# A change to a kernel

A Trainium2 kernel in Tile. Each change is traced through the code before it is run; then its result is given, and at the end why.

## The inputs

The reference program's inputs, by name, type and shape:

~~~text
L0_attn_hidden_states: float32 [16, 512, 256]
L0_attn_W_in: float32 [256, 1024]
L0_attn_conv_w: float32 [4, 512]
L0_attn_conv_b: float32 [512]
L0_attn_W_x: float32 [512, 48]
L0_attn_W_dt: float32 [16, 512]
L0_attn_b_dt: float32 [512]
L0_attn_A_log: float32 [512, 16]
L0_attn_D: float32 [512]
L0_attn_W_out: float32 [512, 256]
L0_ffn_w_gate: float32 [704, 256]
L0_ffn_w_up: float32 [704, 256]
L0_ffn_w_down: float32 [256, 704]
L1_attn_Wq: float32 [256, 256]
L1_attn_bq: float32 [256]
L1_attn_Wk: float32 [256, 256]
L1_attn_bk: float32 [256]
L1_attn_Wv: float32 [256, 256]
L1_attn_bv: float32 [256]
L1_attn_Wo: float32 [256, 256]
L1_attn_bo: float32 [256]
L1_ffn_base_w: float32 [256, 256]
L1_ffn_base_b: float32 [256]
L1_ffn_lora_A: float32 [256, 8]
L1_ffn_lora_B: float32 [8, 8, 256]
L1_ffn_router_w: float32 [8, 256]
L1_ffn_router_b: float32 [8]
~~~

## The kernel

This version passes the check below. Parts that the changes do not touch are left out, as marked.

~~~python
from contextlib import ExitStack
import concourse.bass as bass
import concourse.tile as tile
from concourse import mybir
from concourse._compat import with_exitstack
from concourse.masks import make_identity
F32 = mybir.dt.float32
BF16 = mybir.dt.bfloat16
AF = mybir.ActivationFunctionType
ALU = mybir.AluOpType
AX = mybir.AxisListType
PSUM = bass.MemoryType.PSUM
P = 128
NB, SEQ, D = 16, 512, 256
NC4 = SEQ // P
KD = D // P
DFF = 704
KF = 6
BLK = 16
DI = 512
NDC = DI // P
NS = 16
DTR = 16
DCONV = 4
NH, HD = 16, 16
NE, NR = 8, 8
NX = NE * NR + 1
EPS = 1e-5
MASKED = -1e30
@with_exitstack
def macaron_kernel(
    ctx: ExitStack,
    tc: tile.TileContext,
# ... lines 34 to 61 left out
):
    nc = tc.nc
    const = ctx.enter_context(tc.tile_pool(name="const", bufs=1))
    lnp = ctx.enter_context(tc.tile_pool(name="ln", bufs=2))
    ident = const.tile([P, P], F32, name="ident")
    make_identity(nc, ident)
    ones = const.tile([1, P], F32, name="ones")
    nc.gpsimd.memset(ones, 1.0)
    eps = const.tile([P, 1], F32, name="eps")
    nc.gpsimd.memset(eps, EPS)
    xs = []
    for b in range(NB):
        xb = const.tile([P, NC4, D], F32, name=f"x{b}", tag=f"x{b}")
        xs.append(xb)
    def load_x(b):
        nc.sync.dma_start(out=xs[b], in_=hidden[b].rearrange("(c p) d -> p c d", p=P))
    def store_x(b):
        nc.sync.dma_start(out=out[b].rearrange("(c p) d -> p c d", p=P), in_=xs[b])
    def layernorm(b):
        x = xs[b]
        st = lnp.tile([P, NC4, 6], F32, name="st", tag="st")
        mv = lnp.tile([P, NC4, 2], F32, name="mv", tag="mv")
        for c in range(NC4):
            nc.vector.bn_stats(out=st[:, c, :], in_=x[:, c, :])
            nc.vector.bn_aggr(out=mv[:, c, :], in_=st[:, c, :])
        sd = lnp.tile([P, NC4], F32, name="sd", tag="sd")
        nc.scalar.activation(sd, mv[:, :, 1], AF.Sqrt, bias=eps)
        rs = lnp.tile([P, NC4], F32, name="rs", tag="rs")
        nc.vector.reciprocal(rs, sd)
        xh = lnp.tile([P, NC4, D], F32, name="xh", tag="xh")
        for c in range(NC4):
            nc.vector.tensor_scalar(
                xh[:, c, :], x[:, c, :], mv[:, c, 0:1], rs[:, c : c + 1],
                op0=ALU.subtract, op1=ALU.mult,
            )
        return xh
    def transpose_seq(xh, dst, psum_pool, tag):
        for k in range(KD):
            pt = psum_pool.tile([P, SEQ], F32, name="pt", tag=tag)
            for c in range(NC4):
                nc.tensor.transpose(
                    pt[:, c * P : (c + 1) * P], xh[:, c, k * P : (k + 1) * P], ident
                )
            nc.scalar.copy(dst[:, k, :], pt)
    def quantise(pool, src, dst, n):
# ... lines 107 to 109 left out
        sc = pool.tile([P, nb], F32, name="sc", tag="q_sc")
# ... lines 111 to 114 left out
        ri = pool.tile([P, nb], F32, name="ri", tag="q_ri")
        nc.vector.reciprocal(ri, sc)
        sg = pool.tile([P, n], F32, name="sg", tag="q_sg")
# ... lines 118 to 122 left out
        v = pool.tile([P, n], F32, name="v", tag="q_v")
# ... lines 124 to 128 left out
        hi = pool.tile([P, n], F32, name="hi", tag="q_hi")
        lo = pool.tile([P, n], F32, name="lo", tag="q_lo")
# ... lines 131 to 137 left out
        nc.gpsimd.tensor_tensor(dst, hi, sg, op=ALU.mult)
    def ffn_weights(wpool):
        wgT = wpool.tile([P, KD, DFF], F32, name="wgT")
        wuT = wpool.tile([P, KD, DFF], F32, name="wuT")
        wdT = wpool.tile([P, KF, D], F32, name="wdT")
        with tc.tile_pool(name="wq", bufs=1) as wq, tc.tile_pool(
            name="wq_ps", bufs=2, space=PSUM
        ) as wps:
            nfull = DFF // P
            rest = DFF - nfull * P
            for src, dst in ((w_gate, wgT), (w_up, wuT)):
                raw = wq.tile([P, KF, D], F32, name="raw", tag="raw", bufs=2)
                nc.vector.memset(raw[:, nfull, :], 0.0)
                nc.sync.dma_start(
                    out=raw[:, :nfull, :],
                    in_=src[: nfull * P, :].rearrange("(c p) k -> p c k", p=P),
                )
                nc.sync.dma_start(out=raw[:rest, nfull, :], in_=src[nfull * P :, :])
                q = wq.tile([P, KF, D], F32, name="q", tag="q", bufs=2)
                quantise(
                    wq, raw.rearrange("p c k -> p (c k)"),
                    q.rearrange("p c k -> p (c k)"), KF * D,
                )
                for k in range(KD):
                    for c0, c1 in ((0, 4), (4, KF)):
                        pt = wps.tile([P, 4, P], F32, name="pt", tag="pt")
                        for c in range(c0, c1):
                            nc.tensor.transpose(
                                pt[:, c - c0, :], q[:, c, k * P : (k + 1) * P], ident
                            )
                        w = min(c1 * P, DFF) - c0 * P
                        nc.scalar.copy(
                            dst[:, k, c0 * P : c0 * P + w],
                            pt.rearrange("p c f -> p (c f)")[:, :w],
                        )
            raw = wq.tile([P, KD, DFF], F32, name="rawd", tag="raw", bufs=2)
            nc.sync.dma_start(out=raw, in_=w_down.rearrange("(c p) k -> p c k", p=P))
            q = wq.tile([P, KD, DFF], F32, name="qd", tag="q", bufs=2)
            quantise(
                wq, raw.rearrange("p c k -> p (c k)"),
                q.rearrange("p c k -> p (c k)"), KD * DFF,
            )
            for f in range(KF):
                fw = min(P, DFF - f * P)
                pt = wps.tile([P, 4, P], F32, name="pt", tag="pt")
                for c in range(KD):
                    nc.tensor.transpose(
                        pt[:fw, c, :], q[:, c, f * P : f * P + fw], ident
                    )
                nc.scalar.copy(
                    wdT[:fw, f, :].rearrange("p (c m) -> p c m", c=KD), pt[:fw, :KD, :]
                )
        return wgT, wuT, wdT
    def ffn_phase(weights, first):
        wgT, wuT, wdT = weights
        HF = DFF // 2
        with tc.tile_pool(name="f", bufs=2) as fp, tc.tile_pool(
            name="f_ps", bufs=2, space=PSUM
        ) as ps:
            xTs, hqs = {}, {}
            def part_x(b):
                xh = layernorm(b)
                xq = fp.tile([P, NC4, D], F32, name="xq", tag="xq")
                quantise(
                    fp, xh.rearrange("p c d -> p (c d)"),
                    xq.rearrange("p c d -> p (c d)"), NC4 * D,
                )
                xT = fp.tile([P, KD, SEQ], F32, name="xT", tag="xT")
                transpose_seq(xq, xT, ps, "tr")
                xTs[b] = xT
            def part_h(b, pair):
                xT = xTs[b]
                h = fp.tile([P, 2, DFF], F32, name="h", tag="h")
                for j in range(2):
                    c = pair * 2 + j
                    for half in range(2):
                        cols = slice(half * HF, (half + 1) * HF)
                        g = ps.tile([P, HF], F32, name="g", tag="g")
                        u = ps.tile([P, HF], F32, name="u", tag="u")
# ... lines 217 to 222 left out
                        sl = fp.tile([P, HF], F32, name="sl", tag="sl", bufs=3)
                        nc.scalar.activation(sl, g, AF.Silu)
                        nc.vector.tensor_tensor(h[:, j, cols], sl, u, op=ALU.mult)
                hq = fp.tile([P, 2, DFF], F32, name="hq", tag="hq")
# ... lines 227 to 231 left out
            def part_o(b, pair):
                hq = hqs.pop((b, pair))
                for j in range(2):
                    c = pair * 2 + j
                    hT = fp.tile([P, KF, P], F32, name="hT", tag="hT")
                    for f0, f1 in ((0, 4), (4, KF)):
                        pt = ps.tile([P, 4, P], F32, name="pt", tag="tr")
                        for f in range(f0, f1):
                            fw = min(P, DFF - f * P)
                            nc.tensor.transpose(
                                pt[:fw, f - f0, :], hq[:, j, f * P : f * P + fw], ident
                            )
                        if f1 == KF:
                            nc.scalar.copy(hT[:, 4, :], pt[:, 0, :])
                            nc.scalar.copy(hT[:64, 5, :], pt[:64, 1, :])
                        else:
                            nc.scalar.copy(hT[:, f0:f1, :], pt)
                    o = ps.tile([P, D], F32, name="o", tag="o")
                    for f in range(KF):
                        fw = min(P, DFF - f * P)
                        nc.tensor.matmul(
                            o, lhsT=hT[:fw, f, :], rhs=wdT[:fw, f, :],
                            start=(f == 0), stop=(f == KF - 1),
                        )
                    xc = xs[b][:, c, :]
                    nc.vector.scalar_tensor_tensor(
                        xc, o, 0.5, xc, op0=ALU.mult, op1=ALU.add
                    )
# ... lines 260 to 276 left out
    def mamba_phase():
        with tc.tile_pool(name="mw", bufs=1) as mw, tc.tile_pool(
            name="m1", bufs=1
        ) as m1, tc.tile_pool(name="m2", bufs=2) as m2, tc.tile_pool(
            name="m_y", bufs=1, space=PSUM
        ) as ps_y, tc.tile_pool(name="m_bc", bufs=1, space=PSUM) as ps_bc, tc.tile_pool(
            name="m_ps", bufs=2, space=PSUM
        ) as ps:
            w_in = mw.tile([P, KD, 2 * DI], F32, name="w_in")
            nc.sync.dma_start(out=w_in, in_=W_in.rearrange("(k p) f -> p k f", p=P))
            PW = 80
            w_x = mw.tile([P, NDC, PW], F32, name="w_x")
# ... lines 289 to 295 left out
            w_dt = mw.tile([DTR, DI], F32, name="w_dt")
            nc.sync.dma_start(out=w_dt, in_=W_dt)
            w_out = mw.tile([P, NDC, D], F32, name="w_out")
            nc.sync.dma_start(out=w_out, in_=W_out.rearrange("(c p) f -> p c f", p=P))
            cw = mw.tile([P, NDC, DCONV], F32, name="cw")
            nc.sync.dma_start(out=cw, in_=conv_wT.rearrange("(c p) k -> p c k", p=P))
            a_neg = mw.tile([P, NDC, NS], F32, name="a_neg")
# ... lines 303 to 306 left out
            for name, src in (("cb", conv_b), ("bdt", b_dt), ("dsk", D_skip)):
                t = mw.tile([P, NDC], F32, name=name)
# ... lines 309 to 311 left out
            def in_proj(xT, f):
                p = ps.tile([P, SEQ], F32, name="p", tag="mm")
                for k in range(KD):
                    nc.tensor.matmul(
                        p, lhsT=w_in[:, k, f * P : (f + 1) * P], rhs=xT[:, k, :],
                        start=(k == 0), stop=(k == KD - 1),
                    )
                return p
            def prepare(b):
                xh = layernorm(b)
                yield
                xT = m1.tile([P, KD, SEQ], F32, name="xT", tag="xT")
                transpose_seq(xh, xT, ps, "mm")
                yield
                u = m2.tile([P, NDC, SEQ], F32, name="u", tag="u")
                for c in range(NDC):
                    xp = m1.tile([P, SEQ + DCONV - 1], F32, name="xp", tag="xp", bufs=2)
# ... lines 329 to 344 left out
                pp = ps.tile([PW, SEQ], F32, name="pp", tag="mm")
# ... lines 346 to 350 left out
                proj = m2.tile([PW, SEQ], F32, name="proj", tag="proj")
                nc.scalar.copy(proj, pp)
                yield
                dt = m2.tile([P, NDC, SEQ], F32, name="dt", tag="dt")
                dtu = m2.tile([P, NDC, SEQ], F32, name="dtu", tag="dtu")
                for c in range(NDC):
                    p = ps.tile([P, SEQ], F32, name="p", tag="mm")
# ... lines 358 to 369 left out
                for c in range(NDC):
                    e = dtu[:, c, :]
                    lg = m2.tile([P, SEQ], F32, name="lg", tag="da", bufs=4)
                    nc.scalar.activation(lg, e, AF.Ln, bias=1.0)
                    w1 = m1.tile([P, SEQ], F32, name="w1", tag="w1", bufs=2)
# ... lines 375 to 387 left out
            def gate(b):
                zs = m1.tile([P, NDC, SEQ], F32, name="zs", tag="zs")
                for c in range(NDC):
                    p = in_proj(state[b][0], NDC + c)
                    nc.scalar.activation(zs[:, c, :], p, AF.Silu)
                return zs
            def finish(b, zs, y):
# ... lines 395 to 403 left out
                for t in range(NC4):
                    o = ps.tile([P, SEQ], F32, name="o", tag="mm")
# ... lines 406 to 412 left out
            def row_to_all(proj, row, n, tag):
                p = ps_bc.tile([P, SEQ], F32, name=tag, tag=tag)
                nc.tensor.matmul(
                    p, lhsT=ident[row : row + NS, row + n : row + n + 1].to_broadcast([NS, P]),
                    rhs=proj[row : row + NS, :], start=True, stop=True,
                )
                return p
            for _ in prepare(0):
                pass
            for b in range(NB):
# ... lines 423 to 425 left out
                y = ps_y.tile([P, NDC, SEQ], F32, name="y", tag="y")
                for n in range(NS):
                    bp = row_to_all(proj, 32, n, "bp")
                    cp = row_to_all(proj, 64, n, "cp")
                    bs = m2.tile([P, SEQ], F32, name="bs", tag="bs")
                    nc.scalar.copy(bs, bp)
                    for half in range(2):
                        cs = slice(2 * half, 2 * half + 2)
                        bx = m2.tile([P, 2, SEQ], F32, name="bx", tag="bx")
# ... lines 435 to 438 left out
                        h = m2.tile([P, 2, SEQ], F32, name="h", tag="h")
                        for j in range(2):
                            c = 2 * half + j
                            da = m2.tile([P, SEQ], F32, name="da", tag="da", bufs=4)
# ... lines 443 to 460 left out
    def lora_weights(wpool):
        wb = wpool.tile([P, KD, D], F32, name="lw_base")
        nc.sync.dma_start(out=wb, in_=base_wT.rearrange("(k p) f -> p k f", p=P))
        wr = wpool.tile([P, KD, NE + NR], F32, name="lw_small")
        nc.sync.dma_start(
            out=wr[:, :, :NE], in_=router_wT.rearrange("(k p) f -> p k f", p=P)
        )
        nc.sync.dma_start(
            out=wr[:, :, NE:], in_=lora_A.rearrange("(k p) f -> p k f", p=P)
        )
        lb = wpool.tile([NX, D], F32, name="lw_B")
        nc.sync.dma_start(out=lb[: NE * NR, :], in_=lora_B.rearrange("e r d -> (e r) d"))
        nc.vector.tensor_scalar(
            lb[: NE * NR, :], lb[: NE * NR, :], 2.0, None, op0=ALU.mult
        )
        nc.sync.dma_start(out=lb[NE * NR :, :], in_=base_b.unsqueeze(0))
        br = wpool.tile([1, NE + NR], F32, name="lw_br")
        nc.vector.memset(br, 0.0)
        nc.sync.dma_start(out=br[:, :NE], in_=router_b.unsqueeze(0))
        return wb, wr, lb, br
    def lora_phase(weights, last):
        wb, wr, lb, br = weights
        with tc.tile_pool(name="l", bufs=2) as lp, tc.tile_pool(
            name="l_ps", bufs=2, space=PSUM
        ) as ps:
            def part_g(b):
                xh = layernorm(b)
                xT = lp.tile([P, KD, SEQ], F32, name="xT", tag="xT")
                transpose_seq(xh, xT, ps, "tr")
                sm = ps.tile([P, NC4, NE + NR], F32, name="sm", tag="sm")
                for c in range(NC4):
                    for k in range(KD):
                        nc.tensor.matmul(
                            sm[:, c, :], lhsT=xT[:, k, c * P : (c + 1) * P],
                            rhs=wr[:, k, :], start=(k == 0), stop=False,
                        )
                    nc.tensor.matmul(sm[:, c, :], lhsT=ones, rhs=br, start=False, stop=True)
                s = lp.tile([P, NC4, NE + NR], F32, name="s", tag="s")
                nc.vector.tensor_copy(s, sm)
                lg, mid = s[:, :, :NE], s[:, :, NE:]
                mx = lp.tile([P, NC4], F32, name="mx", tag="mx")
                nc.vector.tensor_reduce(mx, lg, axis=AX.X, op=ALU.max)
                ex = lp.tile([P, NC4, NE], F32, name="ex", tag="ex")
                nc.vector.tensor_tensor(
                    ex, lg, mx.unsqueeze(2).to_broadcast([P, NC4, NE]), op=ALU.subtract
                )
                nc.scalar.activation(ex, ex, AF.Exp)
                nc.vector.tensor_reduce(mx, ex, axis=AX.X, op=ALU.add)
                nc.vector.reciprocal(mx, mx)
                gt = lp.tile([P, NC4, NE], BF16, name="gt", tag="gt")
                nc.vector.tensor_tensor(
                    gt, ex, mx.unsqueeze(2).to_broadcast([P, NC4, NE]), op=ALU.mult
                )
                cb = lp.tile([P, NC4, NX], F32, name="cb", tag="cb")
                nc.gpsimd.memset(cb[:, :, NE * NR :], 1.0)
                for c in range(NC4):
                    nc.vector.tensor_tensor(
                        cb[:, c, : NE * NR].rearrange("p (e r) -> p e r", e=NE),
                        gt[:, c, :].unsqueeze(2).to_broadcast([P, NE, NR]),
                        mid[:, c, :].unsqueeze(1).to_broadcast([P, NE, NR]), op=ALU.mult,
                    )
                return xT, cb
            def part_o(b, xT, cb):
                pt = ps.tile([NX, SEQ], F32, name="pt", tag="ct")
                for c in range(NC4):
                    nc.tensor.transpose(
                        pt[:, c * P : (c + 1) * P], cb[:, c, :], ident
                    )
                cT = lp.tile([NX, SEQ], F32, name="cT", tag="cT")
                nc.scalar.copy(cT, pt)
                for c in range(NC4):
                    o = ps.tile([P, D], F32, name="o", tag="o")
                    tok = slice(c * P, (c + 1) * P)
                    for k in range(KD):
                        nc.tensor.matmul(
                            o, lhsT=xT[:, k, tok], rhs=wb[:, k, :], start=(k == 0), stop=False
                        )
                    nc.tensor.matmul(o, lhsT=cT[:, tok], rhs=lb, start=False, stop=True)
                    xc = xs[b][:, c, :]
                    nc.vector.scalar_tensor_tensor(
                        xc, o, 0.5, xc, op0=ALU.mult, op1=ALU.add
                    )
                if last:
                    store_x(b)
            made = part_g(0)
            for b in range(NB):
                cur = made
                if b + 1 < NB:
                    made = part_g(b + 1)
                part_o(b, *cur)
    def attn_phase():
        with tc.tile_pool(name="aw", bufs=1) as aw, tc.tile_pool(
            name="a", bufs=2
        ) as ap, tc.tile_pool(name="a_ps", bufs=2, space=PSUM) as ps:
            wqk, bqk = [], []
            for name, w, bias in (("q", Wq, bq), ("k", Wk, bk)):
                t = aw.tile([P, KD, NH, 32], F32, name=f"w{name}")
                nc.vector.memset(t, 0.0)
                for k in range(KD):
                    nc.sync.dma_start(
                        out=t[:, k, :, :HD],
                        in_=w[k * P : (k + 1) * P, :].rearrange("p (h e) -> p h e", e=HD),
                    )
                bt = aw.tile([P, NH // 4], F32, name=f"b{name}")
                nc.vector.memset(bt, 0.0)
                src = bias.rearrange("(j i e) -> i e j", i=4, e=HD)
                for i in range(4):
                    nc.sync.dma_start(out=bt[32 * i : 32 * i + HD, :], in_=src[i])
                wqk.append(t.rearrange("p k h e -> p k (h e)"))
                bqk.append(bt)
            nc.vector.tensor_scalar(bqk[0], bqk[0], 0.25, None, op0=ALU.mult)
            wvo = []
            for name, w in (("v", Wv), ("o", Wo)):
                t = aw.tile([P, KD, D], F32, name=f"w{name}")
                nc.sync.dma_start(out=t, in_=w.rearrange("(k p) f -> p k f", p=P))
                wvo.append(t)
            brow = aw.tile([1, 2, D], F32, name="brow")
            nc.sync.dma_start(out=brow[:, 0, :], in_=bv.unsqueeze(0))
            nc.sync.dma_start(out=brow[:, 1, :], in_=bo.unsqueeze(0))
            rel = aw.tile([P, SEQ], F32, name="rel")
            nc.gpsimd.iota(
                rel, pattern=[[1, SEQ]], base=P - SEQ, channel_multiplier=-1,
                allow_small_or_imprecise_dtypes=True,
            )
            band = aw.tile([P, NH, SEQ], F32, name="band")
            for h in range(NH):
                slope = 2.0 ** (-8.0 / NH * (h + 1))
                nc.vector.tensor_scalar(band[:, h, :], rel, slope, None, op0=ALU.mult)
                nc.gpsimd.affine_select(
                    out=band[:, h, :], in_=band[:, h, :], compare_op=ALU.is_ge,
                    fill=MASKED, base=SEQ - P, pattern=[[-1, SEQ]], channel_multiplier=1,
                )
            def project(b):
                xh = layernorm(b)
                xT = ap.tile([P, KD, SEQ], F32, name="xT", tag="xT")
                transpose_seq(xh, xT, ps, "mm")
                yield
                qk = []
                for i, scale in ((0, 0.25), (1, 1.0)):
                    t = ap.tile([P, NH // 4, SEQ], F32, name="qk", tag=f"qk{i}")
                    for j in range(NH // 4):
                        p = ps.tile([P, SEQ], F32, name="p", tag="mm")
                        for k in range(KD):
                            nc.tensor.matmul(
                                p, lhsT=wqk[i][:, k, j * P : (j + 1) * P], rhs=xT[:, k, :],
                                start=(k == 0), stop=(k == KD - 1),
                            )
                        nc.scalar.activation(
                            t[:, j, :], p, AF.Identity, bias=bqk[i][:, j : j + 1], scale=scale
                        )
                        yield
                    qk.append(t)
                v = ap.tile([P, NC4, D], F32, name="v", tag="v")
                for c in range(NC4):
                    p = ps.tile([P, SEQ], F32, name="p", tag="mm")
                    for k in range(KD):
                        nc.tensor.matmul(
                            p[:, :D], lhsT=xT[:, k, c * P : (c + 1) * P], rhs=wvo[0][:, k, :],
                            start=(k == 0), stop=False,
                        )
                    nc.tensor.matmul(
                        p[:, :D], lhsT=ones, rhs=brow[:, 0, :], start=False, stop=True
                    )
                    nc.scalar.copy(v[:, c, :], p[:, :D])
                    yield
                made[b] = (qk[0], qk[1], v)
            made = {}
            def score(b, t, h):
                q, k, _ = made[b]
                ln = (t + 1) * P
                r0 = 32 * (h % 4)
                s = ps.tile([P, SEQ], F32, name="s", tag="s")
                nc.tensor.matmul(
                    s[:, :ln], lhsT=q[r0 : r0 + HD, h // 4, t * P : (t + 1) * P],
                    rhs=k[r0 : r0 + HD, h // 4, :ln], start=True, stop=True,
                )
                neg = ap.tile([P, SEQ], F32, name="neg", tag="neg", bufs=3)
                nm = ap.tile([P, 1], F32, name="nm", tag="nm", bufs=4)
                nc.vector.tensor_tensor_reduce(
                    out=neg[:, :ln], in0=s[:, :ln], in1=band[:, h, SEQ - ln :],
                    scale=-1.0, scalar=-MASKED, op0=ALU.add, op1=ALU.min, accum_out=nm,
                )
                return neg, nm
            def weigh(t, h, neg, nm, sums):
                ln = (t + 1) * P
                e = ap.tile([P, SEQ], F32, name="e", tag="e", bufs=3)
                nc.scalar.activation(
                    e[:, :ln], neg[:, :ln], AF.Exp, bias=nm, scale=-1.0,
                    accum_out=sums[:, h : h + 1],
                )
                pt = ps.tile([P, SEQ], F32, name="pt", tag="pt")
                for c in range(t + 1):
                    nc.tensor.transpose(
                        pt[:, c * P : (c + 1) * P], e[:, c * P : (c + 1) * P], ident
                    )
                eT = ap.tile([P, SEQ], F32, name="eT", tag="eT", bufs=3)
                if h % 2:
                    nc.scalar.copy(eT[:, :ln], pt[:, :ln])
                else:
                    nc.vector.tensor_copy(eT[:, :ln], pt[:, :ln])
                return eT
            def apply(b, t, h, eT, o):
                v = made[b][2]
                cols = slice(h * HD, (h + 1) * HD)
                for c in range(t + 1):
                    nc.tensor.matmul(
                        o[:, cols], lhsT=eT[:, c * P : (c + 1) * P], rhs=v[:, c, cols],
                        start=(c == 0), stop=(c == t),
                    )
            def close(b, t, sums, o):
                ri = ap.tile([P, NH], F32, name="ri", tag="ri")
                nc.vector.reciprocal(ri, sums)
                os = ap.tile([P, NH, HD], F32, name="os", tag="os")
                nc.vector.tensor_tensor(
                    os, o.rearrange("p (h e) -> p h e", e=HD),
                    ri.unsqueeze(2).to_broadcast([P, NH, HD]), op=ALU.mult,
                )
                of = os.rearrange("p h e -> p (h e)")
                p = ps.tile([P, SEQ], F32, name="p", tag="mm")
                for k in range(KD):
                    nc.tensor.transpose(
                        p[:, k * P : (k + 1) * P], of[:, k * P : (k + 1) * P], ident
                    )
                oT = ap.tile([P, D], F32, name="oT", tag="oT")
                nc.scalar.copy(oT, p[:, :D])
                r = ps.tile([P, SEQ], F32, name="r", tag="mm")
                for k in range(KD):
                    nc.tensor.matmul(
                        r[:, :D], lhsT=oT[:, k * P : (k + 1) * P], rhs=wvo[1][:, k, :],
                        start=(k == 0), stop=False,
                    )
                nc.tensor.matmul(r[:, :D], lhsT=ones, rhs=brow[:, 1, :], start=False, stop=True)
                xc = xs[b][:, t, :]
                nc.vector.tensor_tensor(xc, xc, r[:, :D], op=ALU.add)
            for _ in project(0):
                pass
            scored, weighed, closing = [], [], []
            def step_apply():
                b, t, h, eT, sums, o = weighed.pop(0)
                apply(b, t, h, eT, o)
                if h == NH - 1:
                    close(b, t, sums, o)
            def step_weigh():
                b, t, h, neg, nm, sums, o = scored.pop(0)
                weighed.append((b, t, h, weigh(t, h, neg, nm, sums), sums, o))
            for b in range(NB):
                ahead = project(b + 1) if b + 1 < NB else iter(())
                for t in range(NC4):
                    sums = ap.tile([P, NH], F32, name="sums", tag="sums", bufs=3)
                    o = ps.tile([P, D], F32, name="o", tag="o")
                    for h in range(NH):
                        scored.append((b, t, h, *score(b, t, h), sums, o))
                        if len(scored) > 1:
                            step_weigh()
                        if len(weighed) > 1:
                            step_apply()
                        if h % 4 == 1:
                            next(ahead, None)
                while scored:
                    step_weigh()
                while weighed:
                    step_apply()
                for _ in ahead:
                    pass
                del made[b]
    with tc.tile_pool(name="fw", bufs=1) as fw:
        weights = ffn_weights(fw)
        ffn_phase(weights, True)
        mamba_phase()
        ffn_phase(weights, False)
    lw = ctx.enter_context(tc.tile_pool(name="lw", bufs=1))
    weights = lora_weights(lw)
    lora_phase(weights, False)
    attn_phase()
    lora_phase(weights, True)
_INS = [
    "L0_attn_hidden_states",
# ... lines 738 to 764 left out
_TRANSPOSED = {"L0_attn_conv_w", "L1_ffn_base_w", "L1_ffn_router_w"}
_OUTS = [((NB, SEQ, D), "float32")]
def kernel(**inputs):
    import numpy as _np
    import concourse.bacc as _bacc
    import concourse.tile as _tile
    from concourse import mybir as _mybir
    from concourse.bass_utils import run_bass_kernel_spmd as _run
    nc = _bacc.Bacc("TRN2", target_bir_lowering=False, num_devices=1)
    arrays, args = {}, []
    for name in _INS:
        a = _np.asarray(inputs[name])
        a = _np.ascontiguousarray(a.T if name in _TRANSPOSED else a)
        arrays[f"in_{name}_dram"] = a
        args.append(
            nc.dram_tensor(
                f"in_{name}_dram", a.shape, _mybir.dt.from_np(a.dtype), kind="ExternalInput"
            ).ap()
        )
    for i, (shape, dtype) in enumerate(_OUTS):
        dt = _mybir.dt.from_np(_np.dtype(dtype))
        args.append(nc.dram_tensor(f"out_{i}_dram", shape, dt, kind="ExternalOutput").ap())
    with _tile.TileContext(nc) as tc:
        macaron_kernel(tc, *args)
    r = _run(nc, [arrays], core_ids=[0])
    got = tuple(r.results[0][f"out_{i}_dram"] for i in range(len(_OUTS)))
    return got[0]
~~~

## The check

Each version is built for the chip and then run in the instruction-level simulator with its race detector on. The run must end, and the outputs must be finite and agree with the reference within bounds. A version can fail by a data race, a semaphore race, a deadlock, NaN or inf, wrong values, a read of memory that it has not written, or a refusal by the build. The simulator fills memory that was never written with NaN and refuses most reads of bytes that still belong to an earlier tile. Tile gives a tile its slot at its first write; tiles of one tag take their slots in the order in which the code first writes them, while other ready work may be reordered; a deadlock over slots is found when the kernel is built.

## Change 1, to the kernel above

~~~diff
--- before.py
+++ after.py
@@ -549,11 +549,19 @@
                     made = part_g(b + 1)
                 part_o(b, *cur)
     def attn_phase():
+        RS, RM = HD, HD + 1
+        NJ = NH // 4
+        HV = HD + 1
+        VW = NH * HV + 16
+        EOFF = (0, 512, 896, 1152)
+        EW = 1280
         with tc.tile_pool(name="aw", bufs=1) as aw, tc.tile_pool(
             name="a", bufs=2
-        ) as ap, tc.tile_pool(name="a_ps", bufs=2, space=PSUM) as ps:
-            wqk, bqk = [], []
-            for name, w, bias in (("q", Wq, bq), ("k", Wk, bk)):
+        ) as ap, tc.tile_pool(name="a_s", bufs=3, space=PSUM) as ps_s, tc.tile_pool(
+            name="a_ps", bufs=2, space=PSUM
+        ) as ps:
+            wqk = []
+            for name, w in (("q", Wq), ("k", Wk)):
                 t = aw.tile([P, KD, NH, 32], F32, name=f"w{name}")
                 nc.vector.memset(t, 0.0)
                 for k in range(KD):
@@ -561,168 +569,288 @@
                         out=t[:, k, :, :HD],
                         in_=w[k * P : (k + 1) * P, :].rearrange("p (h e) -> p h e", e=HD),
                     )
-                bt = aw.tile([P, NH // 4], F32, name=f"b{name}")
-                nc.vector.memset(bt, 0.0)
-                src = bias.rearrange("(j i e) -> i e j", i=4, e=HD)
-                for i in range(4):
-                    nc.sync.dma_start(out=bt[32 * i : 32 * i + HD, :], in_=src[i])
                 wqk.append(t.rearrange("p k h e -> p k (h e)"))
-                bqk.append(bt)
-            nc.vector.tensor_scalar(bqk[0], bqk[0], 0.25, None, op0=ALU.mult)
             wvo = []
             for name, w in (("v", Wv), ("o", Wo)):
                 t = aw.tile([P, KD, D], F32, name=f"w{name}")
                 nc.sync.dma_start(out=t, in_=w.rearrange("(k p) f -> p k f", p=P))
                 wvo.append(t)
-            brow = aw.tile([1, 2, D], F32, name="brow")
-            nc.sync.dma_start(out=brow[:, 0, :], in_=bv.unsqueeze(0))
-            nc.sync.dma_start(out=brow[:, 1, :], in_=bo.unsqueeze(0))
-            rel = aw.tile([P, SEQ], F32, name="rel")
+            bvb = aw.tile([P, D], F32, name="bvb")
+            nc.sync.dma_start(out=bvb, in_=bv.unsqueeze(0).to_broadcast([P, D]))
+            bob = aw.tile([P, D], F32, name="bob")
+            nc.sync.dma_start(out=bob, in_=bo.unsqueeze(0).to_broadcast([P, D]))
+            bq_t = aw.tile([P, NJ], F32, name="bq_t")
+            nc.vector.memset(bq_t, 0.0)
+            bk_t = aw.tile([P, NJ], F32, name="bk_t")
+            nc.vector.memset(bk_t, 0.0)
+            for bt, bias in ((bq_t, bq), (bk_t, bk)):
+                src = bias.rearrange("(j i e) -> i e j", i=4, e=HD)
+                for i in range(4):
+                    nc.sync.dma_start(out=bt[32 * i : 32 * i + HD, :], in_=src[i])
+            nc.vector.tensor_scalar(bq_t, bq_t, 0.25, None, op0=ALU.mult)
+            prow = aw.tile([P, 1], F32, name="prow")
+            for i in range(4):
+                nc.gpsimd.iota(
+                    prow[32 * i : 32 * i + 32, :], pattern=[[0, 1]], base=0,
+                    channel_multiplier=1, allow_small_or_imprecise_dtypes=True,
+                )
+            is_s = aw.tile([P, 1], F32, name="is_s")
+            nc.vector.tensor_scalar(is_s, prow, float(RS), None, op0=ALU.is_equal)
+            neg_m = aw.tile([P, 1], F32, name="neg_m")
+            nc.vector.tensor_scalar(
+                neg_m, prow, float(RM), -1.0, op0=ALU.is_equal, op1=ALU.mult
+            )
+            nc.vector.tensor_scalar(bq_t, bq_t, is_s, None, op0=ALU.add)
+            slope = aw.tile([P, NJ], F32, name="slope")
+            for h in range(NH):
+                i, j = h % 4, h // 4
+                nc.vector.memset(
+                    slope[32 * i : 32 * i + 32, j : j + 1], 2.0 ** (-8.0 / NH * (h + 1))
+                )
+            nc.vector.tensor_scalar(slope, slope, is_s, None, op0=ALU.mult)
+            nc.vector.tensor_scalar(bk_t, bk_t, neg_m, None, op0=ALU.add)
+            pos = aw.tile([P, SEQ], F32, name="pos")
             nc.gpsimd.iota(
-                rel, pattern=[[1, SEQ]], base=P - SEQ, channel_multiplier=-1,
+                pos, pattern=[[1, SEQ]], base=0, channel_multiplier=0,
                 allow_small_or_imprecise_dtypes=True,
             )
-            band = aw.tile([P, NH, SEQ], F32, name="band")
-            for h in range(NH):
-                slope = 2.0 ** (-8.0 / NH * (h + 1))
-                nc.vector.tensor_scalar(band[:, h, :], rel, slope, None, op0=ALU.mult)
-                nc.gpsimd.affine_select(
-                    out=band[:, h, :], in_=band[:, h, :], compare_op=ALU.is_ge,
-                    fill=MASKED, base=SEQ - P, pattern=[[-1, SEQ]], channel_multiplier=1,
-                )
+            kadd = aw.tile([P, NJ, SEQ], F32, name="kadd")
+            for j in range(NJ):
+                nc.vector.tensor_scalar(
+                    kadd[:, j, :], pos, slope[:, j : j + 1], bk_t[:, j : j + 1],
+                    op0=ALU.mult, op1=ALU.add,
+                )
+            id16 = aw.tile([P, P], BF16, name="id16")
+            nc.vector.tensor_copy(id16, ident)
+            mask = aw.tile([P, P], BF16, name="mask")
+            nc.vector.memset(mask, 0.0)
+            nc.gpsimd.affine_select(
+                out=mask, in_=mask, compare_op=ALU.is_ge, fill=MASKED, base=0,
+                pattern=[[-1, P]], channel_multiplier=1,
+            )
+            mxs, vas = [], []
+            for r in range(2):
+                mx = aw.tile([P, NC4, 4, 32], F32, name=f"mx{r}")
+                nc.gpsimd.memset(mx, 0.0)
+                mxs.append(mx)
+                va = aw.tile([P, NC4, VW], F32, name=f"va{r}")
+                nc.gpsimd.memset(va, 1.0)
+                vas.append(va)
+            qs, ks = {}, {}
             def project(b):
                 xh = layernorm(b)
+                nc.gpsimd.tensor_tensor(
+                    xs[b], xs[b], bob.unsqueeze(1).to_broadcast([P, NC4, D]), op=ALU.add
+                )
                 xT = ap.tile([P, KD, SEQ], F32, name="xT", tag="xT")
                 transpose_seq(xh, xT, ps, "mm")
                 yield
-                qk = []
-                for i, scale in ((0, 0.25), (1, 1.0)):
-                    t = ap.tile([P, NH // 4, SEQ], F32, name="qk", tag=f"qk{i}")
-                    for j in range(NH // 4):
-                        p = ps.tile([P, SEQ], F32, name="p", tag="mm")
+                for half in range(2):
+                    p = ps.tile([P, 2, D], F32, name="p", tag="mm")
+                    for c in range(2):
+                        t = 2 * half + c
                         for k in range(KD):
                             nc.tensor.matmul(
-                                p, lhsT=wqk[i][:, k, j * P : (j + 1) * P], rhs=xT[:, k, :],
-                                start=(k == 0), stop=(k == KD - 1),
+                                p[:, c, :], lhsT=xT[:, k, t * P : (t + 1) * P],
+                                rhs=wvo[0][:, k, :], start=(k == 0), stop=(k == KD - 1),
                             )
-                        nc.scalar.activation(
-                            t[:, j, :], p, AF.Identity, bias=bqk[i][:, j : j + 1], scale=scale
-                        )
-                        yield
-                    qk.append(t)
-                v = ap.tile([P, NC4, D], F32, name="v", tag="v")
-                for c in range(NC4):
+                    dst = vas[b % 2][:, 2 * half : 2 * half + 2, : NH * HV]
+                    nc.vector.tensor_tensor(
+                        dst.rearrange("p c (h e) -> p c h e", e=HV)[:, :, :, :HD],
+                        p.rearrange("p c (h e) -> p c h e", e=HD),
+                        bvb.rearrange("p (h e) -> p h e", e=HD).unsqueeze(1).to_broadcast(
+                            [P, 2, NH, HD]
+                        ),
+                        op=ALU.add,
+                    )
+                    yield
+                for j in range(NJ):
+                    cols = slice(j * P, (j + 1) * P)
                     p = ps.tile([P, SEQ], F32, name="p", tag="mm")
                     for k in range(KD):
                         nc.tensor.matmul(
-                            p[:, :D], lhsT=xT[:, k, c * P : (c + 1) * P], rhs=wvo[0][:, k, :],
-                            start=(k == 0), stop=False,
-                        )
-                    nc.tensor.matmul(
-                        p[:, :D], lhsT=ones, rhs=brow[:, 0, :], start=False, stop=True
-                    )
-                    nc.scalar.copy(v[:, c, :], p[:, :D])
+                            p, lhsT=wqk[0][:, k, cols], rhs=xT[:, k, :],
+                            start=(k == 0), stop=(k == KD - 1),
+                        )
+                    q = ap.tile([P, SEQ], F32, name="q", tag="q", bufs=6)
+                    nc.scalar.activation(
+                        q, p, AF.Identity, bias=bq_t[:, j : j + 1], scale=0.25
+                    )
+                    qs[b, j] = q
                     yield
-                made[b] = (qk[0], qk[1], v)
-            made = {}
-            def score(b, t, h):
-                q, k, _ = made[b]
-                ln = (t + 1) * P
-                r0 = 32 * (h % 4)
-                s = ps.tile([P, SEQ], F32, name="s", tag="s")
-                nc.tensor.matmul(
-                    s[:, :ln], lhsT=q[r0 : r0 + HD, h // 4, t * P : (t + 1) * P],
-                    rhs=k[r0 : r0 + HD, h // 4, :ln], start=True, stop=True,
-                )
-                neg = ap.tile([P, SEQ], F32, name="neg", tag="neg", bufs=3)
-                nm = ap.tile([P, 1], F32, name="nm", tag="nm", bufs=4)
-                nc.vector.tensor_tensor_reduce(
-                    out=neg[:, :ln], in0=s[:, :ln], in1=band[:, h, SEQ - ln :],
-                    scale=-1.0, scalar=-MASKED, op0=ALU.add, op1=ALU.min, accum_out=nm,
-                )
-                return neg, nm
-            def weigh(t, h, neg, nm, sums):
-                ln = (t + 1) * P
-                e = ap.tile([P, SEQ], F32, name="e", tag="e", bufs=3)
+                    p = ps.tile([P, SEQ], F32, name="p", tag="mm")
+                    for k in range(KD):
+                        nc.tensor.matmul(
+                            p, lhsT=wqk[1][:, k, cols], rhs=xT[:, k, :],
+                            start=(k == 0), stop=(k == KD - 1),
+                        )
+                    kk = ap.tile([P, SEQ], F32, name="kk", tag="kk", bufs=6)
+                    nc.vector.tensor_tensor(kk, p, kadd[:, j, :], op=ALU.add)
+                    ks[b, j] = kk
+                    yield
+            def peak_step(b, j, part, pair):
+                q, k = qs[b, j], ks[b, j]
+                mx = mxs[(b * NJ + j) % 2]
+                s = ps_s.tile([P, 2, SEQ], F32, name="s", tag="s")
+                tiles = (((0, 0), (1, P)), ((2, 0),), ((3, 0),))[part]
+                for n, (t, off) in enumerate(tiles):
+                    ln = (t + 1) * P
+                    for i in range(2):
+                        r0 = 32 * (2 * pair + i)
+                        nc.tensor.matmul(
+                            s[:, i, off : off + ln],
+                            lhsT=q[r0 : r0 + HD + 1, t * P : (t + 1) * P],
+                            rhs=k[r0 : r0 + HD + 1, :ln],
+                            start=(n == 0), stop=False, skip_group_check=True,
+                        )
+                for i in range(2):
+                    for t, off in tiles:
+                        nc.tensor.matmul(
+                            s[:, i, off + t * P : off + (t + 1) * P], lhsT=id16, rhs=mask,
+                            start=False, stop=True, skip_group_check=True,
+                        )
+                for t, off in tiles:
+                    nc.vector.tensor_reduce(
+                        mx[:, t, 2 * pair : 2 * pair + 2, RM],
+                        s[:, :, off : off + (t + 1) * P], axis=AX.X, op=ALU.max,
+                    )
+            def peak_rows(b, j):
+                mx = mxs[(b * NJ + j) % 2]
+                p = ps.tile([P, SEQ], F32, name="p", tag="mm")
+                for t in range(NC4):
+                    nc.tensor.transpose(
+                        p[:, t * P : (t + 1) * P],
+                        mx[:, t, :, :].rearrange("p i e -> p (i e)"), ident,
+                    )
+                q = qs[b, j]
+                nc.vector.tensor_tensor(q, q, p, op=ALU.add)
+            def weigh_step(b, j, part, pair, eT):
+                q, k = qs[b, j], ks[b, j]
+                s = ps_s.tile([P, 2, SEQ], F32, name="s", tag="s")
+                chunks = ((0,), (1,), (2, 3))[part]
+                e0 = EOFF[chunks[0]]
+                for n, c in enumerate(chunks):
+                    off = EOFF[c] - e0
+                    w = SEQ - c * P
+                    for i in range(2):
+                        r0 = 32 * (2 * pair + i)
+                        nc.tensor.matmul(
+                            s[:, i, off : off + w],
+                            lhsT=k[r0 : r0 + HD + 2, c * P : (c + 1) * P],
+                            rhs=q[r0 : r0 + HD + 2, c * P :],
+                            start=(n == 0), stop=True, skip_group_check=True,
+                        )
+                w = 512 if part == 0 else 384
                 nc.scalar.activation(
-                    e[:, :ln], neg[:, :ln], AF.Exp, bias=nm, scale=-1.0,
-                    accum_out=sums[:, h : h + 1],
-                )
-                pt = ps.tile([P, SEQ], F32, name="pt", tag="pt")
-                for c in range(t + 1):
+                    eT[:, 2 * pair : 2 * pair + 2, e0 : e0 + w], s[:, :, :w], AF.Exp
+                )
+                if pair == 1:
+                    for c in chunks:
+                        blk = eT[:, :, EOFF[c] : EOFF[c] + P]
+                        nc.gpsimd.affine_select(
+                            out=blk, in_=blk, compare_op=ALU.is_ge, fill=0.0, base=0,
+                            pattern=[[0, 4], [1, P]], channel_multiplier=-1,
+                        )
+            def apply_part(b, j, eT, o, chunks):
+                va = vas[b % 2]
+                for c in chunks:
+                    for i in range(4):
+                        h = 4 * j + i
+                        nc.tensor.matmul(
+                            o[32 * i : 32 * i + 32, c * P :],
+                            lhsT=va[:, c, h * HV : h * HV + 32],
+                            rhs=eT[:, i, EOFF[c] : EOFF[c] + SEQ - c * P],
+                            start=(c == 0), stop=(c == NC4 - 1),
+                        )
+            def divide(j, o, os):
+                oT = ap.tile([P, SEQ], F32, name="oT", tag="oT")
+                nc.scalar.copy(oT, o)
+                yield
+                p = ps.tile([P, NC4, 4, 32], F32, name="p", tag="mm")
+                for t in range(NC4):
                     nc.tensor.transpose(
-                        pt[:, c * P : (c + 1) * P], e[:, c * P : (c + 1) * P], ident
-                    )
-                eT = ap.tile([P, SEQ], F32, name="eT", tag="eT", bufs=3)
-                if h % 2:
-                    nc.scalar.copy(eT[:, :ln], pt[:, :ln])
-                else:
-                    nc.vector.tensor_copy(eT[:, :ln], pt[:, :ln])
-                return eT
-            def apply(b, t, h, eT, o):
-                v = made[b][2]
-                cols = slice(h * HD, (h + 1) * HD)
-                for c in range(t + 1):
-                    nc.tensor.matmul(
-                        o[:, cols], lhsT=eT[:, c * P : (c + 1) * P], rhs=v[:, c, cols],
-                        start=(c == 0), stop=(c == t),
-                    )
-            def close(b, t, sums, o):
-                ri = ap.tile([P, NH], F32, name="ri", tag="ri")
-                nc.vector.reciprocal(ri, sums)
-                os = ap.tile([P, NH, HD], F32, name="os", tag="os")
+                        p[:, t, :, :].rearrange("p i e -> p (i e)"),
+                        oT[:, t * P : (t + 1) * P], ident,
+                    )
+                ri = ap.tile([P, NC4, 4], F32, name="ri", tag="ri")
+                nc.vector.reciprocal(ri, p[:, :, :, HD])
                 nc.vector.tensor_tensor(
-                    os, o.rearrange("p (h e) -> p h e", e=HD),
-                    ri.unsqueeze(2).to_broadcast([P, NH, HD]), op=ALU.mult,
-                )
-                of = os.rearrange("p h e -> p (h e)")
-                p = ps.tile([P, SEQ], F32, name="p", tag="mm")
+                    os[:, :, 64 * j : 64 * j + 64].rearrange("p t (i e) -> p t i e", e=HD),
+                    p[:, :, :, :HD],
+                    ri.unsqueeze(3).to_broadcast([P, NC4, 4, HD]), op=ALU.mult,
+                )
+                yield
+            def close(b, os):
+                oT = ap.tile([P, KD, SEQ], F32, name="oTk", tag="oTk", bufs=1)
                 for k in range(KD):
-                    nc.tensor.transpose(
-                        p[:, k * P : (k + 1) * P], of[:, k * P : (k + 1) * P], ident
-                    )
-                oT = ap.tile([P, D], F32, name="oT", tag="oT")
-                nc.scalar.copy(oT, p[:, :D])
-                r = ps.tile([P, SEQ], F32, name="r", tag="mm")
-                for k in range(KD):
-                    nc.tensor.matmul(
-                        r[:, :D], lhsT=oT[:, k * P : (k + 1) * P], rhs=wvo[1][:, k, :],
-                        start=(k == 0), stop=False,
-                    )
-                nc.tensor.matmul(r[:, :D], lhsT=ones, rhs=brow[:, 1, :], start=False, stop=True)
-                xc = xs[b][:, t, :]
-                nc.vector.tensor_tensor(xc, xc, r[:, :D], op=ALU.add)
+                    p = ps.tile([P, SEQ], F32, name="p", tag="mm")
+                    for t in range(NC4):
+                        nc.tensor.transpose(
+                            p[:, t * P : (t + 1) * P], os[:, t, k * P : (k + 1) * P], ident
+                        )
+                    nc.scalar.copy(oT[:, k, :], p)
+                    yield
+                for half in range(2):
+                    r = ps.tile([P, 2, D], F32, name="r", tag="mm")
+                    for c in range(2):
+                        t = 2 * half + c
+                        for k in range(KD):
+                            nc.tensor.matmul(
+                                r[:, c, :], lhsT=oT[:, k, t * P : (t + 1) * P],
+                                rhs=wvo[1][:, k, :], start=(k == 0), stop=(k == KD - 1),
+                            )
+                    xc = xs[b][:, 2 * half : 2 * half + 2, :]
+                    nc.vector.tensor_tensor(xc, xc, r, op=ALU.add)
+                    yield
+            units = [(b, j) for b in range(NB) for j in range(NJ)]
             for _ in project(0):
                 pass
-            scored, weighed, closing = [], [], []
-            def step_apply():
-                b, t, h, eT, sums, o = weighed.pop(0)
-                apply(b, t, h, eT, o)
-                if h == NH - 1:
-                    close(b, t, sums, o)
-            def step_weigh():
-                b, t, h, neg, nm, sums, o = scored.pop(0)
-                weighed.append((b, t, h, weigh(t, h, neg, nm, sums), sums, o))
-            for b in range(NB):
-                ahead = project(b + 1) if b + 1 < NB else iter(())
-                for t in range(NC4):
-                    sums = ap.tile([P, NH], F32, name="sums", tag="sums", bufs=3)
-                    o = ps.tile([P, D], F32, name="o", tag="o")
-                    for h in range(NH):
-                        scored.append((b, t, h, *score(b, t, h), sums, o))
-                        if len(scored) > 1:
-                            step_weigh()
-                        if len(weighed) > 1:
-                            step_apply()
-                        if h % 4 == 1:
-                            next(ahead, None)
-                while scored:
-                    step_weigh()
-                while weighed:
-                    step_apply()
-                for _ in ahead:
-                    pass
-                del made[b]
+            ahead = iter(())
+            eTs, oss, side = {}, {}, []
+            def aside(n):
+                for _ in range(n):
+                    while side:
+                        if next(side[0], side) is side:
+                            side.pop(0)
+                            continue
+                        break
+                    else:
+                        next(ahead, None)
+            for u in range(len(units) + 2):
+                A = units[u] if u < len(units) else None
+                C = units[u - 1] if 0 <= u - 1 < len(units) else None
+                Dn = units[u - 2] if u >= 2 else None
+                if A and A[1] == 0:
+                    for _ in ahead:
+                        pass
+                    ahead = project(A[0] + 1) if A[0] + 1 < NB else iter(())
+                steps = [(part, pair) for part in range(3) for pair in range(2)]
+                if C:
+                    eTs[C] = ap.tile([P, 4, EW], F32, name="eT", tag="eT")
+                if Dn:
+                    if Dn[1] == 0:
+                        oss[Dn[0]] = ap.tile([P, NC4, D], F32, name="os", tag="os")
+                    o = ps.tile([P, SEQ], F32, name="o", tag="mm")
+                    apply_part(*Dn, eTs[Dn], o, (0, 1))
+                for n, (part, pair) in enumerate(steps):
+                    if A:
+                        peak_step(*A, part, pair)
+                    if n == 0:
+                        if C:
+                            peak_rows(*C)
+                        if Dn:
+                            apply_part(*Dn, eTs[Dn], o, (2, 3))
+                            side.append(divide(Dn[1], o, oss[Dn[0]]))
+                            aside(1)
+                            del eTs[Dn]
+                            if Dn[1] == NJ - 1:
+                                side.append(close(Dn[0], oss.pop(Dn[0])))
+                    if C:
+                        weigh_step(*C, part, pair, eTs[C])
+                    if n:
+                        aside(1)
+            while side:
+                aside(1)
     with tc.tile_pool(name="fw", bufs=1) as fw:
         weights = ffn_weights(fw)
         ffn_phase(weights, True)
~~~

### Trace

1. Hunks in order.
   - Constants: RS=16, RM=17, NJ=4, HV=17, VW=288, EOFF, EW=1280.
   - Pools: `a_s` (PSUM, bufs=3) is new beside `a_ps` (bufs=2).
   - Setup: `bqk`, `brow`, `rel` and `band` go. `bvb`, `bob`, `bq_t`, `bk_t`, `prow`, `is_s`, `neg_m`, `slope`, `pos`, `kadd`, `id16`, `mask`, `mxs` and `vas` come.
   - `project` adds `bob` to `xs[b]`, fills `vas[b % 2]`, and makes tags `q` and `kk` (bufs=6).
   - `score`/`weigh`/`apply`/`close` become `peak_step`, `peak_rows`, `weigh_step`, `apply_part`, `divide` and `close`.
   - The driver is a three-stage loop over 64 units with a `side` list.

2. PSUM. `s` is [P,2,512] fp32, 4 KiB or two banks; three slots make six. Tag `mm` takes one bank in each of two slots. The total is eight, exactly full. Each `s[:, i, ...]` stays in bank i, and every matmul output is at most 512 columns.

3. SBUF in bytes per partition.
   - const: 65536 + 512 + 512 + 32 = 66592. `ln`: 8576. `lw`: 3264.
   - `aw`: 8192 + 4096 + 2048 + 192 (small columns) + 2048 + 8192 + 512 + 4096 + 9216 = 38592.
   - `a`: xT 8192, q 12288, kk 12288, eT 40960, oT 4096, ri 128, os 8192, oTk 4096 = 90240.
   - The sum is 207264, against about 212992 usable (the Trainium skill's SBUF page: 224 KiB less 16 KiB). It fits with about 5,600 to spare.

4. Augmented rows. `wqk` columns 16..31 of each head are zero by the memset. Is q row 16 equal to 1? `bq_t` is scaled by 0.25 before `is_s` is added, so row 16 holds 1 and row 17 holds 0. `kadd` is pos*slope + bk_t: `slope` survives only on row 16, and row 17 gets -1 from `neg_m`. This relies on `iota` counting channels from the operand's first partition in each quadrant. The Trainium skill does not say so; the four base=0 calls are consistent with that reading. Rows 0..15 give 0.25(q+bq)·(k+bk). Softmax drops the missing -slope*query term, so the bias is equivalent.

5. Peak pass, part 0. For n=0, t=0, `start=True` clears bank i and writes columns 0..127. For n=1, t=1, `start=False` writes 128..383, where the bits are clear, so it overwrites. The mask matmul follows with `start=False` on 0..127 and 256..383, where the bits are set, so it adds 0 or -1e30. The PSUM page gives exactly these rules. Parts 1 and 2 hold one tile each, 384 and 512 wide. Within one `s` tile, row tiles 32*(2*pair+i) go to different banks i, so its two disjoint row tiles share no bank. The reduction writes `mx[:, t, 2*pair:2*pair+2, 17]`, [P,2] from [P,2,ln].

6. `peak_rows`: `mx[:, t]` is 128 columns, all memset, and its transpose puts the maximum in row 32i+17 and zero elsewhere. `q` is then increased by one PSUM input, which is legal. `mxs` alternates: unit u writes one parity while C=u-1 reads the other. Both peak and max exist before `weigh_step` of the same C.

7. `weigh_step` writes keys by queries. Part 0 is c=0 with w=512. Part 1 is c=1 with w=384. Part 2 has c=2 at 0..255 and c=3 at 256..383, the latter with `start=False` on cleared bits. The `eT` writes end at 896+384=1280=EW. Every column is written.

8. What values does the unmasked `AF.Exp` receive? The mask sits only in the peak pass; here the future keys of the diagonal block pass through Exp, and `affine_select` zeroes them afterwards. The argument is q·k' + slope*k' - max. For b=0, h=0, query 0, the only allowed key is 0, so max = q0·k0. At key 127 the argument is 0.70711*127 + q0·(k127-k0) = 89.80 + delta. The natural log of the largest fp32 is 88.72. So Exp gives inf wherever delta exceeds about -1.08. At distance 126 the argument is 89.10 + delta, also over. Only a strongly negative delta escapes.

9. How many chances? Sixteen batches each have query 0 of chunk 0 with keys 126 and 127 (and query 1 with key 127), and later chunks have similar corners, lowered only if an earlier key raises the maximum. With delta of either sign, inf in `eT` is practically certain. It is first met at unit u=1, step (0,0), pair 0, i=0. The `affine_select` with `fill=0.0` comes only at `pair == 1`; it selects, so inf does not reach `apply_part`. The old code exponentiated band-masked values at or below zero, so it never made inf.

10. `vas`: memset 1.0, V at h*17..h*17+15, and the ones column at h*17+16 kept. Head 15 reads 255..286, inside 288. Output rows 17..31 are finite junk from the next head, or for head 15 from the padding that keeps the memset's 1.0. `o[32*i:32*i+32, c*P:]` with `start=(c==0)` clears only quadrant i, and c=0 covers all 512 columns. `divide` reads column 16 as the sum and 0..15 as the values. Head 4j+i lands at 64j+16i, correct.

11. Slots and the driver. `divide` takes two side steps and `close` four. With j=3 that is six, equal to the six `aside(1)` calls, so `side` is empty at each unit start and `o` is copied at once. `project` has eleven yields. A middle batch gets 4+0+4+4 ahead steps.
    - In the first batch, unit 1 at n=3 writes q tile number 6, which needs the slot of q(0,0), still read by `weigh_step` at n=4 and 5. Is that a cycle? Those matmuls need `s` slots and the `eT` already started, and nothing from `mm`, `q` or `kk`. They can be scheduled ahead while the q write waits. kk number 6 at n=4 resolves the same way.
    - In middle batches q number 4b+6 needs number 4b, last read in unit 4b+1, and is written in 4b+2. `eT` and `os` with bufs=2 hold the live pairs.

12. `xs[b]` plus `bob` on GpSimd follows the layernorm reads by tile tracking. All its operands are SBUF. `close` adds `r` to the same tile later. The bias is added once.

13. Weighing. Geometry, space, slots and indices all close, and final values would be right because the select discards the overflow. What remains is step 8: ScalarE writes inf into `eT` before the select. The check names inf as a failure, and this is met on every schedule. The uncertainty is whether the simulator checks intermediate writes or only final outputs. The forecast is a stop on a non-finite result at the first `Exp` of `weigh_step`.

Verdict before the run: it produces NaN or inf (chance of passing: 36 in 100).

### Result

The version produced NaN or inf.

~~~text
NonfiniteError: dt.float32@s_20978_set:[[1024, 128], [1, 1024]]_acted has 10 nonfinite elements, 0.00762939453125%
~~~

## Trying a fix

Step 8 found it: 10 of the 128 by 1024 elements of `s`, `w = 512`, overflow in `Exp`. The transposed mask must precede it. Separately, `project(b + 1)` overwrites `vas[(b + 1) % 2]` in unit (b, 0), before unit (b, 1) applies (b-1, 3); a third buffer, paid by one `xT`, mends it.

~~~diff
--- before.py
+++ after.py
@@ -634,4 +634,5 @@
                 nc.gpsimd.memset(mx, 0.0)
                 mxs.append(mx)
+            for r in range(3):
                 va = aw.tile([P, NC4, VW], F32, name=f"va{r}")
                 nc.gpsimd.memset(va, 1.0)
@@ -643,5 +644,5 @@
                     xs[b], xs[b], bob.unsqueeze(1).to_broadcast([P, NC4, D]), op=ALU.add
                 )
-                xT = ap.tile([P, KD, SEQ], F32, name="xT", tag="xT")
+                xT = ap.tile([P, KD, SEQ], F32, name="xT", tag="xT", bufs=1)
                 transpose_seq(xh, xT, ps, "mm")
                 yield
@@ -655,5 +656,5 @@
                                 rhs=wvo[0][:, k, :], start=(k == 0), stop=(k == KD - 1),
                             )
-                    dst = vas[b % 2][:, 2 * half : 2 * half + 2, : NH * HV]
+                    dst = vas[b % 3][:, 2 * half : 2 * half + 2, : NH * HV]
                     nc.vector.tensor_tensor(
                         dst.rearrange("p c (h e) -> p c h e", e=HV)[:, :, :, :HD],
@@ -739,5 +740,12 @@
                             lhsT=k[r0 : r0 + HD + 2, c * P : (c + 1) * P],
                             rhs=q[r0 : r0 + HD + 2, c * P :],
-                            start=(n == 0), stop=True, skip_group_check=True,
+                            start=(n == 0), stop=False, skip_group_check=True,
+                        )
+                for i in range(2):
+                    for c in chunks:
+                        off = EOFF[c] - e0
+                        nc.tensor.matmul(
+                            s[:, i, off : off + P], lhsT=mask, rhs=id16,
+                            start=False, stop=True, skip_group_check=True,
                         )
                 w = 512 if part == 0 else 384
@@ -753,5 +761,5 @@
                         )
             def apply_part(b, j, eT, o, chunks):
-                va = vas[b % 2]
+                va = vas[b % 3]
                 for c in chunks:
                     for i in range(4):
~~~

`mask` as `lhsT` and `id16` as `rhs` give the mask with keys on partitions, so future keys reach `Exp` near -1e30 and the rest at most about zero. The flags copy `peak_step`. The third `va` adds 4608 bytes and the single `xT` returns 4096: 207776 in all. One `xT` adds no cycle, since each `project` is drained before the next. A fault in `apply_part` or later may still be hidden. Chance of passing: 80 in 100.

The patched version passed the check.

The run confirms that the two mends together meet the check; the patched version was not run on a chip. No run tested `vas[b % 3]` without the mask matmuls. The patch cures both faults. It gives up the second `xT` buffer, though by the figures of step 3 the third `va` would fit beside it (211872 of about 212992 bytes), and leaves the `affine_select` in `weigh_step` redundant. Another place would be `project`, which could write the V halves after `apply_part` for (b-1, 3).

## Why change 1 failed

The deciding rule comes from the message: an activation result must be finite, even if later code discards it. `affine_select(... fill=0.0 ...)` came afterwards, at `pair == 1`. By the code, the select overwrote the inf elements before `apply_part`, so this overflow alone reaches no chip output: only the checker objects (not run). The old kernel added `band`, with `MASKED`, before its maximum and Exp.

The second fault is harmful, and no run showed it alone. Its rule: Tile orders accesses to a tile as the code writes them, so a write placed before the last read of the old data hands that read the new data, with no race. A buffer rotated by hand needs one copy for each batch still in use, here b-1, b and b+1. The old kernel made a new `v` tile for each batch and finished batch b before it went on.

The trace in hindsight. Steps 8 and 9 decided it, and the cause was right.

Step 13, "final values would be right", is false. In unit 4b the `side` work takes n=0 and n=1, so `ahead` runs at n=2 to 5, and both V halves of batch b+1 go into `vas[(b + 1) % 2]` at n=3 and n=4. `apply_part` for (b-1, 3) reads that same buffer in unit 4b+1, for b from 1 to 14: wrong values for heads 12 to 15. The patched version has `b % 3`.

Step 11, "`side` is empty at each unit start", is false: after the unit whose `Dn` has j=3 the exhausted `close` generator remains, harmlessly.

Step 4 relied on `iota` counting channels from the operand's first partition. The patched version's pass bears that out in the simulator: with another count, rows 16 and 17 of most heads would lack the slope and the peak. Step 13's doubt about intermediate checks is settled.

To carry over. When a causal mask moves from before Exp to after it, bound the Exp argument at the farthest masked key against a maximum that excludes that key. When projection runs ahead of a pipelined reader, count how many batches still need each hand-rotated buffer.
